# A change to a kernel

A Trainium2 kernel in raw Bass. Each change is traced through the code before it is run; then its result is given, and at the end why.

## The inputs

From the reference program:

~~~python
kernel_name = 'mk_seq_preln_d1_jaxref_r8_b95a69'
~~~

The reference program's inputs, by name, type and shape:

~~~text
L0_attn_x: float32 [4, 512, 128]
L0_attn_ln_g: float32 [128]
L0_attn_ln_b: float32 [128]
L0_attn_W_in: float32 [128, 512]
L0_attn_conv_w: float32 [256, 4]
L0_attn_conv_b: float32 [256]
L0_attn_W_xp: float32 [256, 40]
L0_attn_W_dt: float32 [8, 256]
L0_attn_b_dt: float32 [256]
L0_attn_A_log: float32 [256, 16]
L0_attn_D_param: float32 [256]
L0_attn_W_out: float32 [256, 128]
L0_attn_res_scale: float32 [1]
L0_ffn_t_emb: float32 [4, 128]
L0_ffn_sw1: float32 [128, 256]
L0_ffn_sb1: float32 [256]
L0_ffn_sw3: float32 [128, 256]
L0_ffn_sb3: float32 [256]
L0_ffn_sw2: float32 [256, 128]
L0_ffn_sb2: float32 [128]
L0_ffn_w1: float32 [8, 128, 128]
L0_ffn_b1: float32 [8, 128]
L0_ffn_w2: float32 [8, 128, 128]
L0_ffn_b2: float32 [8, 128]
~~~

## The kernel

This version passes the check below. Parts that the changes do not touch are left out, as marked.

~~~python
import concourse.bass as bass
from concourse import mybir
from contextlib import ExitStack
SEQS, T, D = 4, 512, 128
E, N, R, TAPS = 256, 16, 8, 4
HALF = 2
CH = T // 128
EXPERTS, CLASS = 8, T // 8
HID = 256
VECS = 2 + 5 * HALF + EXPERTS
EPS = 1e-5
KEEP = T + TAPS - 1
STATES = 2
# ... lines 14 to 49 stand in the diff
    return [next(j for j in range(8) if experts_of(j)[k] == e) for k in range(2)]
def build(nc, x, ln_g, ln_b, W_in, conv_w, conv_b, W_xp, W_dt, b_dt, A_log, D_param, W_out, res_scale,
          sw1, sb1, sw3, sb3, sw2, sb2, w1, b1, w2, b2, route, out):
    f32, bf16 = mybir.dt.float32, mybir.dt.bfloat16
    ALU, ACT = mybir.AluOpType, mybir.ActivationFunctionType
    USES = bank_uses()
    b_scratch = nc.dram_tensor("b_scratch", (SEQS, N, T), f32, kind="Internal").ap()
    with ExitStack() as ctx:
        def sb(name, shape, dt=f32):
            return ctx.enter_context(nc.sbuf_tensor(name, shape, dt))
        def ps(name, shape):
            return ctx.enter_context(nc.psum_tensor(name, shape, f32))
        def sem(name):
            return ctx.enter_context(nc.semaphore(name))
        ident = sb("ident", [128, 128])
        csel = sb("csel", [SPLIT, N, 128], bf16)
        vec_rows, cols = sb("vec_rows", [VECS, 128]), sb("cols", [128, VECS])
        g_col, b_col = cols[:, 0:1], cols[:, 1:2]
        cb_col, dtb_col, d_col, sb1_col, sb3_col = (cols[:, 2 + 2 * i:4 + 2 * i] for i in range(5))
        b1_col = cols[:, 12:VECS]
        w_in = sb("w_in", [128, 2 * E])
        w_conv = sb("w_conv", [128, TAPS, E])
        xp_in = sb("xp_in", [128, HALF, R + 2 * N])
        w_xp = sb("w_xp", [128, HALF, ROWS])
        w_dt = sb("w_dt", [ROWS, E])
        a_log, a_exp, a_neg = sb("a_log", [128, HALF, N]), sb("a_exp", [128, HALF, N]), sb("a_neg", [128, HALF, N])
        w_out = sb("w_out", [128, HALF, D])
        rs_col = sb("rs_col", [128, 1])
        w_s1, w_s3, w_s2 = sb("w_s1", [128, HID]), sb("w_s3", [128, HID]), sb("w_s2", [128, HALF, D])
# ... lines 79 to 92 stand in the diff
        crest = sb("crest", [SPLIT, T])
        cmid = sb("cmid", [SPLIT, T], bf16)
        bexp, brelu, bln, bcor = (sb(n, [128, HALF, T]) for n in ("bexp", "brelu", "bln", "bcor"))
        dt, wdt = sb("dt", [128, 2, HALF, T]), sb("wdt", [128, 2, HALF, T])
        bbc = sb("bbc", [128, RING * STATES, T])
# ... lines 98 to 103 stand in the diff
        x1, x1b = sb("x1", [128, CH, D]), sb("x1b", [128, CH, D])
        xn2, xT = sb("xn2", [128, CH, D]), sb("xT", [128, T])
        hs1, hs = sb("hs1", [128, HALF, T]), sb("hs", [128, HALF, T])
        he = sb("he", [128, EXPERTS, 2 * CLASS])
        fo, res = sb("fo", [128, T]), sb("res", [128, 2, CH, D])
        decay = [ps(f"decay{i}", [128, T]) for i in range(3)]
        cbc = ps("cbc", [128, T])
        yacc = ps("yacc", [128, HALF, T])
        bank = [ps(f"bank{i}", [128, T]) for i in range(2)]
        x_in = [sem(f"x_in{b}") for b in range(SEQS)]
        in_vecs, in_w_in, in_w_mid, in_w_scan, in_w_ffn = (
# ... lines 115 to 122 stand in the diff
        b_out = sem("b_out")
        bbc_in = [sem(f"bbc_in{i}") for i in range(RING)]
        babs_ok, brelu_ok, bexp_ok, bln_ok = (sem(n) for n in ("babs_ok", "brelu_ok", "bexp_ok", "bln_ok"))
        bcor_ok, bcor2_ok, bsum_ok, dt_ok, wdt_ok = (sem(n) for n in ("bcor_ok", "bcor2_ok", "bsum_ok", "dt_ok", "wdt_ok"))
        filled = sem("filled")
        freed = [sem(f"freed{i}") for i in range(2)]
        decay_ok, drive_ok, scan_ok, hc_ok, cbc_ok, yacc_ok = (
            sem(n) for n in ("decay_ok", "drive_ok", "scan_ok", "hc_ok", "cbc_ok", "yacc_ok"))
        yd_ok, yg_ok, x1_ok, x1b_ok, xn2_ok, xT_ok = (sem(n) for n in ("yd_ok", "yg_ok", "x1_ok", "x1b_ok", "xn2_ok", "xT_ok"))
        hs1_ok, hs_ok, he_ok, fo_ok, res_ok = (sem(n) for n in ("hs1_ok", "hs_ok", "he_ok", "fo_ok", "res_ok"))
# ... lines 133 to 138 stand in the diff
            for b in range(SEQS):
                for jj in range(2):
                    sp.dma_start(xin[64 * jj:64 * jj + 64, b], tokens(x[b])[jj]).then_inc(x_in[b], 16)
                if b == 0:
                    sp.dma_start(w_in[:, :], W_in).then_inc(in_w_in, 16)
                    sp.dma_start(taps.rearrange("p e k -> p (e k)"),
                                 conv_w.rearrange("e k -> (e k)").partition_broadcast(128)).then_inc(in_w_in, 16)
# ... lines 146 to 152 left out
            def load_b(g):
                b, n = divmod(g, N)
                if g >= RING * STATES:
                    sp.wait_ge(drive_ok, g + STATES - RING * STATES)
                at = g % (RING * STATES)
# ... lines 158 to 169 stand in the diff
                    sp.wait_ge(b_out, 16 * (b + 1))
# ... lines 171 to 177 stand in the diff
                        sp.dma_start(tokens(out[b])[jj], res[64 * jj:64 * jj + 64, b % 2]).then_inc(stored, 16)
# ... lines 179 to 185 stand in the diff
                pool.wait_ge(pool_chain, chain[0])
# ... lines 187 to 208 stand in the diff
                if n == 0:
                    pool.wait_ge(wdt_ok, b + 1)
                if g % STATES == 0:
                    pool.wait_ge(bbc_in[g // STATES % RING], 16 * (g // STATES // RING + 1))
                if g >= 3:
                    pool.wait_ge(scan_ok, 2 * (g - 2))
# ... lines 215 to 223 stand in the diff
                                                      fill=1.0, base=-q, pattern=[[-1, N], [0, 128]],
                                                      channel_multiplier=1)
                        if q == ROW_C[-1]:
# ... lines 227 to 290 stand in the diff
            for i, vec in enumerate((ln_g, ln_b, conv_b, b_dt, D_param, sb1, sb3, b1)):
                row = i if i < 2 else 2 * i - 2
                src = vec if len(vec.shape) == 2 else vec.rearrange("(h p) -> h p", p=128)
                act.dma_start(vec_rows[row:row + src.shape[0], :], src).then_inc(in_vecs, 16)
# ... lines 295 to 322 stand in the diff
                        decays(g + 1)
                elif s == "cols":
# ... lines 325 to 377 stand in the diff
                        fn(bexp[:, hf], m[:, :], ACT.Abs, bias=dtb_col[:, hf:hf + 1]).then_inc(babs_ok, 1)
# ... lines 379 to 386 stand in the diff
                    act.wait_ge(fac2_ok, b + 1)
                    if b >= 1:
# ... lines 389 to 425 stand in the diff
            def accumulate(g):
                b, n = divmod(g, N)
                pe.wait_ge(hc_ok, g + 1)
                if n == 0 and b >= 1:
                    pe.wait_ge(yd_ok, 2 * b)
# ... lines 431 to 437 stand in the diff
                    g = N * b + n
                    if n == 0:
                        if b == 0:
                            pe.wait_ge(const_ok, 2)
                        pe.wait_ge(low_ok, b + 1)
                        pe.wait_ge(mid_ok, 2 * (b + 1))
                    if g >= 1:
                        pe.wait_ge(hc_ok, g)
                    mm(cbc[:, :], csel[:, n, :], cparts[:, b % 2], start=True, stop=True).then_inc(cbc_ok, 1)
                    if n >= 1:
                        accumulate(g - 1)
# ... lines 449 to 487 stand in the diff
                    for hf in range(HALF):
                        ins = mm(m[0:ROWS, :], w_xp[:, hf, :], u2[:, b % 2, hf], start=(hf == 0), stop=(hf == 1))
                    ins.then_inc(filled, 1)
# ... lines 491 to 503 stand in the diff
                            ins = mm(m[:, c * D:(c + 1) * D], yg[:, hf, c * 128:(c + 1) * 128], w_out[:, hf, :],
# ... lines 505 to 543 stand in the diff
                    ins.then_inc(filled, 1)
# ... lines 545 to 552 stand in the diff
                for c in range(CH):
                    v.bn_stats(out=stat[:, b, c, :], in_=src[:, c, :]).then_inc(stat_ok, 1)
                for c in range(CH):
# ... lines 556 to 562 stand in the diff
                    g = N * b + n
                    dve.wait_ge(drive_ok, g + 1)
                    for hf in range(HALF):
                        r = 2 * g + hf
                        dve.wait_ge(decay_ok, r + 1)
                        v.tensor_tensor_scan(h[:, g % 2, hf, :], decay[r % 3][:, :], drive[:, g % 3, hf], 0.0,
# ... lines 569 to 574 stand in the diff
                                    in1=cbc[:, :].unsqueeze(1).broadcast_to([128, HALF, T]),
                                    op=ALU.mult).then_inc(hc_ok, 1)
# ... lines 577 to 608 stand in the diff
                    v.tensor_scalar(bcor[:, :, :], bexp[:, :, :], 1.0, 1.0, ALU.add, ALU.subtract).then_inc(bcor_ok, 1)
                    dve.wait_ge(bcor_ok, b + 1)
                    v.tensor_tensor(out=bcor[:, :, :], in0=bexp[:, :, :], in1=bcor[:, :, :],
                                    op=ALU.subtract).then_inc(bcor2_ok, 1)
                elif s == "y":
                    dve.wait_ge(yacc_ok, N * (b + 1))
# ... lines 615 to 637 stand in the diff
                                           op0=ALU.add, op1=ALU.mult).then_inc(hs_ok, 1)
# ... lines 639 to 645 stand in the diff
                    v.scalar_tensor_tensor(out=res[:, b % 2].rearrange("p c d -> p (c d)"), in0=m[:, :], scalar=0.5,
                                           in1=x1b[:, :, :].rearrange("p c d -> p (c d)"),
                                           op0=ALU.mult, op1=ALU.add).then_inc(res_ok, 1)
                    dve.wait_ge(res_ok, b + 1)
                    dve.sem_inc(freed[k], 1)
# ... lines 651 to 654 left out
def kernel(**inputs):
    import numpy as _np
    import concourse.bacc as _bacc
    from concourse import mybir as _mybir
# ... lines 659 to 667 left out
        at = slice(64 * (j % 2), 64 * (j % 2) + 64)
# ... lines 669 to 677 left out
~~~

## The check

Each version is built for the chip and then run in the instruction-level simulator with its race detector on. The run must end, and the outputs must be finite and agree with the reference within bounds. A version can fail by a data race, a semaphore race, a deadlock, NaN or inf, wrong values, a read of memory that it has not written, or a refusal by the build. The simulator fills memory that was never written with NaN and refuses most reads of bytes that still belong to an earlier tile.

## Change 1, to the kernel above

~~~diff
--- before.py
+++ after.py
@@ -14,36 +14,49 @@
 RING = 6
 AHEAD = 8
 ROW_C, ROW_B, ROW_DT, ROWS, SPLIT = (0, 32, 64), 16, 96, 104, 96
-PROJ_STEPS = ["ln1", "xn", "tr1", "u0", "u1", "z0", "z1", "xd", "dt"]
-FFN_STEPS = ["y", "wo", "ln2", "xn2", "tr2", "s0", "s1", "g0", "g1", "eu0", "eu1", "fo", "bt"]
-PROJ_AT = {0: ["ln1"], 1: ["xn"], 2: ["tr1"], 3: ["u0", "u1"], 5: ["z0", "z1"], 7: ["xd"], 9: ["dt"]}
-FFN_AT = {0: ["y"], 2: ["wo"], 3: ["ln2"], 4: ["xn2", "tr2"], 6: ["s0", "s1"], 8: ["g0", "g1"],
-          10: ["eu0"], 11: ["eu1"], 12: ["fo"], 14: ["bt"]}
-BANKS_OF = {"tr1": 1, "u0": 1, "u1": 1, "z0": 1, "z1": 1, "xd": 1, "dt": 2, "wo": 1, "tr2": 1,
-            "s0": 1, "s1": 1, "g0": 1, "g1": 1, "eu0": 1, "eu1": 1, "fo": 1, "bt": 1, "bias": 1, "cols": 1}
-def order():
-    yield ("cols", 0)
-    for s in PROJ_STEPS:
-        yield (s, 0)
-    yield ("bias", 0)
+FIRST = {
+    "PE": [("cols", 0), ("tr1", 0), ("u0a", 0), ("u0b", 0), ("u1a", 0), ("u1b", 0), ("xd", 0), ("dt", 0), ("z0", 0),
+           ("z1", 0), ("tr1", 1), ("tr1", 2), ("tr1", 3), ("bias", 0)],
+    "ACT": [("cols", 0), ("xn", 0), ("tr1", 0), ("xn", 1), ("u0", 0), ("u1", 0), ("xd", 0), ("relu", 0), ("exp", 0),
+            ("ln", 0), ("mid", 0), ("z0", 0), ("z1", 0), ("tr1", 1), ("tr1", 2), ("tr1", 3), ("xres", 0)],
+    "DVE": [("ln1", 0), ("weights", 0), ("cols", 0), ("ln1", 1), ("ln1", 2), ("ln1", 3), ("cor", 0), ("sum", 0),
+            ("dt", 0), ("wdt", 0), ("bias", 0)],
+    "POOL": [("fac1", 0), ("fac1", 1), ("csel", 0), ("rest", 0), ("low", 0)],
+    "SP": [("b_out", 0)],
+}
+PROJ = {
+    "PE": {0: ["u0a"], 1: ["u0b"], 3: ["u1a"], 4: ["u1b"], 5: ["z0", "z1"], 6: ["xd"], 7: ["dt"]},
+    "ACT": {2: ["u0"], 5: ["u1"], 6: ["z0", "z1"], 7: ["xd"], 8: ["relu", "exp"], 10: ["ln", "mid"], 12: ["xres"]},
+    "DVE": {9: ["cor"]},
+    "POOL": {8: ["rest"], 11: ["sum"], 12: ["dt"], 13: ["wdt"], 14: ["low"]},
+    "SP": {7: ["b_out"]},
+}
+FFN = {
+    "PE": {0: ["y"], 2: ["wo"], 6: ["tr2"], 8: ["s0", "s1"], 9: ["g0", "g1"], 10: ["eu0", "eu1"], 11: ["fo0"],
+           12: ["fo1"], 13: ["fo2"], 15: ["bt"]},
+    "ACT": {5: ["xn2"], 7: ["tr2"], 9: ["s0", "s1"], 11: ["eu0", "eu1"], 14: ["fo"]},
+    "DVE": {0: ["y"], 3: ["wo", "ln2"], 10: ["g0", "g1"], 15: ["bt"]},
+    "POOL": {1: ["gate"], 4: ["fac2"], 5: ["x1b"]},
+    "SP": {15: ["store"]},
+}
+LOW_AFTER = next(n for n, steps in PROJ["POOL"].items() if "low" in steps)
+OPENS = {"cols": ["cols"], "bias": ["bias"], "tr1": ["tr1"], "u0a": ["u0"], "u1a": ["u1"], "z0": ["z0"], "z1": ["z1"],
+         "xd": ["xd"], "dt": ["dt0", "dt1"], "wo": ["wo"], "tr2": ["tr2"], "s0": ["s0"], "s1": ["s1"], "g0": ["g0"],
+         "g1": ["g1"], "eu0": ["eu0"], "eu1": ["eu1"], "fo0": ["fo"], "bt": ["bt"]}
+def order(engine):
+    yield from FIRST[engine]
     for b in range(SEQS):
         for n in range(N):
             yield ("unit", b, n)
             if b > 0:
-                for s in FFN_AT.get(n, []):
-                    yield (s, b - 1)
+                yield from ((s, b - 1) for s in FFN[engine].get(n, []))
             if b < SEQS - 1:
-                for s in PROJ_AT.get(n, []):
-                    yield (s, b + 1)
-    for s in FFN_STEPS:
-        yield (s, SEQS - 1)
+                yield from ((s, b + 1) for s in PROJ[engine].get(n, []))
+    for n in range(N):
+        yield from ((s, SEQS - 1) for s in FFN[engine].get(n, []))
 def bank_uses():
-    uses, at = {}, 0
-    for item in order():
-        if item[0] in BANKS_OF:
-            uses[item] = list(range(at, at + BANKS_OF[item[0]]))
-            at += BANKS_OF[item[0]]
-    return uses
+    names = [(name, item[1]) for item in order("PE") if item[0] in OPENS for name in OPENS[item[0]]]
+    return {name: u for u, name in enumerate(names)}
 def experts_of(j):
     return [(11 * j + 7919 * k) % EXPERTS for k in range(2)]
 def classes_of(e):
@@ -79,14 +92,12 @@
         w_e1, w_e2h = sb("w_e1", [128, EXPERTS, 128]), sb("w_e2h", [128, EXPERTS, 128])
         bias_rows, route_sb = sb("bias_rows", [EXPERTS + 1, D]), sb("route_sb", [EXPERTS + 1, CH, 128])
         bias_tok = sb("bias_tok", [128, CH, D])
-        k_eps, k_mhalf, k_one, k_mone = (sb(n, [128, CH]) for n in ("k_eps", "k_mhalf", "k_one", "k_mone"))
+        k_eps, k_mhalf, k_one, k_mone = (sb(n, [128, SEQS, CH]) for n in ("k_eps", "k_mhalf", "k_one", "k_mone"))
         xin = sb("xin", [128, SEQS, CH, D])
         stat1, stat2 = sb("stat1", [128, SEQS, CH, 6]), sb("stat2", [128, SEQS, CH, 6])
         mv1, mv2 = sb("mv1", [128, SEQS, CH, 2]), sb("mv2", [128, SEQS, CH, 2])
-        tiny = sb("tiny", [128, SEQS, 16, CH])
-        xn = sb("xn", [128, CH, D])
-        xres = sb("xres", [128, 2, CH, D])
-        xnT = sb("xnT", [128, 2, KEEP])
+        tiny = sb("tiny", [128, 16, SEQS, CH])
+        xnT = sb("xnT", [128, SEQS, KEEP])
         u2, gz = sb("u2", [128, 2, HALF, T]), sb("gz", [128, 2, HALF, T])
         small = sb("small", [ROWS, 2, T])
         cparts = sb("cparts", [SPLIT, 2, T], bf16)
@@ -98,6 +109,7 @@
         drive = sb("drive", [128, 3, HALF, T])
         h = sb("h", [128, 2, HALF, T])
         hc = sb("hc", [128, 2, HALF, T])
+        xn = hc[:, :, :, :].rearrange("p r h t -> p (r h t)").rearrange("p (b c d) -> p b c d", b=SEQS, c=CH)
         yd, yg = sb("yd", [128, HALF, T]), sb("yg", [128, HALF, T])
         taps = yd[:, :, :].rearrange("p h t -> p (h t)").rearrange("p (e k) -> p e k", k=TAPS)
         w_e2 = yg[:, :, :].rearrange("p h t -> p (h t)").rearrange("p (e c) -> p e c", e=EXPERTS)
@@ -115,8 +127,8 @@
             sem(n) for n in ("in_vecs", "in_w_in", "in_w_mid", "in_w_scan", "in_w_ffn"))
         const_ok, pad_ok, conv_ok, xpz_ok, xpw_ok = (sem(n) for n in ("const_ok", "pad_ok", "conv_ok", "xpz_ok", "xpw_ok"))
         a_ok, aneg_ok, e2h_ok, bias_ok, cols_ok = (sem(n) for n in ("a_ok", "aneg_ok", "e2h_ok", "bias_ok", "cols_ok"))
-        stat1_ok, mv1_ok, fac1_ok, stat2_ok, mv2_ok, fac2_ok = (
-            sem(n) for n in ("stat1_ok", "mv1_ok", "fac1_ok", "stat2_ok", "mv2_ok", "fac2_ok"))
+        stat1_ok, mv1_ok, fac1_ok, facr_ok, stat2_ok, mv2_ok, fac2_ok = (
+            sem(n) for n in ("stat1_ok", "mv1_ok", "fac1_ok", "facr_ok", "stat2_ok", "mv2_ok", "fac2_ok"))
         pool_chain = sem("pool_chain")
         xn_ok, xres_ok, xnT_ok, u2_ok, gz_ok = (sem(n) for n in ("xn_ok", "xres_ok", "xnT_ok", "u2_ok", "gz_ok"))
         small_ok, hi_ok, rest_ok, mid_ok, low_ok = (sem(n) for n in ("small_ok", "hi_ok", "rest_ok", "mid_ok", "low_ok"))
@@ -133,6 +145,20 @@
         stored = sem("stored")
         def tokens(v):
             return v.rearrange("(i c jj) d -> jj i c d", c=CH, jj=2)
+        def softplus_end(eng, on, s, b):
+            if s == "sum":
+                eng.wait_ge(bln_ok, b + 1)
+                eng.wait_ge(brelu_ok, 2 * (b + 1))
+                on.tensor_tensor(out=bln[:, :, :], in0=bln[:, :, :], in1=brelu[:, :, :], op=ALU.add).then_inc(bsum_ok, 1)
+            elif s == "dt":
+                eng.wait_ge(bcor2_ok, b + 1)
+                eng.wait_ge(bsum_ok, b + 1)
+                on.tensor_tensor(out=dt[:, b % 2], in0=bln[:, :, :], in1=bcor[:, :, :], op=ALU.add).then_inc(dt_ok, 1)
+            else:
+                eng.wait_ge(dt_ok, b + 1)
+                if b == 0:
+                    eng.wait_ge(u2_ok, 2)
+                on.tensor_tensor(out=wdt[:, b % 2], in0=dt[:, b % 2], in1=u2[:, b % 2], op=ALU.mult).then_inc(wdt_ok, 1)
         block = ctx.enter_context(nc.Block())
         @block.sync
         def _(sp):
@@ -158,12 +184,12 @@
                 sp.dma_start(bbc[:, at:at + STATES, :].rearrange("p n t -> p (n t)"),
                              b_scratch[b, n:n + STATES, :].rearrange("n t -> (n t)").partition_broadcast(128))\
                   .then_inc(bbc_in[g // STATES % RING], 16)
-            for item in order():
+            for item in order("SP"):
                 if item[0] == "unit":
                     g = N * item[1] + item[2] + AHEAD
                     if g % STATES == 0 and g < N * SEQS:
                         load_b(g)
-                if item[0] == "xd":
+                if item[0] == "b_out":
                     b = item[1]
                     sp.wait_ge(small_ok, b + 1)
                     sp.dma_start(b_scratch[b], small[ROW_B:ROW_B + N, b % 2, :]).then_inc(b_out, 16)
@@ -171,7 +197,7 @@
                     if b == 0:
                         for g in range(0, AHEAD, STATES):
                             load_b(g)
-                if item[0] == "bt":
+                if item[0] == "store":
                     b = item[1]
                     sp.wait_ge(res_ok, b + 1)
                     for jj in range(2):
@@ -179,7 +205,7 @@
             sp.wait_ge(stored, 32 * SEQS)
         @block.gpsimd
         def _(pool):
-            chain = [0]
+            chain, tt = [0], nc.gpsimd.tensor_tensor
             def link(ins):
                 chain[0] += 1
                 ins.then_inc(pool_chain, 1)
@@ -187,22 +213,19 @@
             pool.dma_start(xp_in[:, :, :], W_xp.rearrange("(h p) r -> p h r", p=128)).then_inc(in_w_mid, 16)
             pool.dma_start(w_dt[ROW_DT:ROWS, :], W_dt).then_inc(in_w_mid, 16)
             pool.dma_start(a_log[:, :, :], A_log.rearrange("(h p) n -> p h n", p=128)).then_inc(in_w_scan, 16)
-            nc.gpsimd.memset(k_eps[:, :], EPS)
-            nc.gpsimd.memset(k_mhalf[:, :], -0.5)
-            nc.gpsimd.memset(k_one[:, :], 1.0)
-            nc.gpsimd.memset(k_mone[:, :], -1.0)
+            nc.gpsimd.memset(k_eps[:, :, :], EPS)
+            nc.gpsimd.memset(k_mhalf[:, :, :], -0.5)
+            nc.gpsimd.memset(k_one[:, :, :], 1.0)
+            nc.gpsimd.memset(k_mone[:, :, :], -1.0)
             link(nc.gpsimd.memset(ident[:, :], 0.0))
             nc.gpsimd.affine_select(out=ident[:, :], in_=ident[:, :], compare_op=ALU.not_equal, fill=1.0, base=0,
                                     pattern=[[-1, 128]], channel_multiplier=1).then_inc(const_ok, 1)
-            nc.gpsimd.memset(xnT[:, 0, 0:TAPS - 1], 0.0)
-            nc.gpsimd.memset(xnT[:, 1, 0:TAPS - 1], 0.0).then_inc(pad_ok, 1)
-            def factors(step, b, mv, k):
-                f = [tiny[:, b, k + i, :] for i in range(8)]
-                mean, var = mv[:, b, :, 0], mv[:, b, :, 1]
-                tt = nc.gpsimd.tensor_tensor
-                link(tt(out=f[0], in0=var, in1=k_eps[:, :], op=ALU.add))
-                link(tt(out=f[1], in0=f[0], in1=k_mhalf[:, :], op=ALU.pow))
-                link(tt(out=f[2], in0=mean, in1=k_mone[:, :], op=ALU.mult))
+            nc.gpsimd.memset(xnT[:, :, 0:TAPS - 1], 0.0).then_inc(pad_ok, 1)
+            def factors(mv, seqs, k):
+                f = [tiny[:, k + i, seqs, :] for i in range(8)]
+                link(tt(out=f[0], in0=mv[:, seqs, :, 1], in1=k_eps[:, seqs, :], op=ALU.add))
+                link(tt(out=f[1], in0=f[0], in1=k_mhalf[:, seqs, :], op=ALU.pow))
+                link(tt(out=f[2], in0=mv[:, seqs, :, 0], in1=k_mone[:, seqs, :], op=ALU.mult))
                 return f
             def unit(g):
                 b, n = divmod(g, N)
@@ -215,9 +238,15 @@
                 nc.gpsimd.tensor_tensor(out=drive[:, g % 3], in0=wdt[:, b % 2],
                                         in1=bbc[:, g % (RING * STATES), :].unsqueeze(1).broadcast_to([128, HALF, T]),
                                         op=ALU.mult).then_inc(drive_ok, 1)
-            tt = nc.gpsimd.tensor_tensor
-            for item in order():
-                if item[0] == "bias":
+            for item in order("POOL"):
+                s, b = item[0], item[1]
+                if s == "unit":
+                    g = N * b + item[2]
+                    if g == 0:
+                        unit(0)
+                    if g + 1 < N * SEQS:
+                        unit(g + 1)
+                elif s == "csel":
                     link(nc.gpsimd.memset(csel[:, :, :], 0.0))
                     for q in ROW_C:
                         ins = nc.gpsimd.affine_select(out=csel[:, :, :], in_=csel[:, :, :], compare_op=ALU.not_equal,
@@ -227,64 +256,49 @@
                             ins.then_inc(const_ok, 1)
                         else:
                             link(ins)
-                elif item[0] == "unit":
-                    g = N * item[1] + item[2]
-                    if g == 0:
-                        unit(0)
-                    if item[2] < N - 1:
-                        unit(g + 1)
-                elif item[0] == "ln1":
-                    b = item[1]
-                    pool.wait_ge(mv1_ok, CH * (b + 1))
-                    f = factors("ln1", b, mv1, 0)
+                elif s == "fac1":
+                    seqs = slice(0, 1) if b == 0 else slice(1, SEQS)
+                    pool.wait_ge(mv1_ok, CH if b == 0 else CH * SEQS)
+                    f = factors(mv1, seqs, 0)
                     link(tt(out=f[3], in0=f[1], in1=f[1], op=ALU.mult))
-                    link(tt(out=f[4], in0=f[3], in1=mv1[:, b, :, 1], op=ALU.mult))
-                    link(tt(out=f[5], in0=f[4], in1=k_eps[:, :], op=ALU.add))
-                    link(tt(out=f[6], in0=f[5], in1=k_mhalf[:, :], op=ALU.pow))
+                    link(tt(out=f[4], in0=f[3], in1=mv1[:, seqs, :, 1], op=ALU.mult))
+                    link(tt(out=f[5], in0=f[4], in1=k_eps[:, seqs, :], op=ALU.add))
+                    link(tt(out=f[6], in0=f[5], in1=k_mhalf[:, seqs, :], op=ALU.pow))
                     link(tt(out=f[7], in0=f[6], in1=f[1], op=ALU.mult))
-                    tt(out=tiny[:, b, 12, :], in0=f[7], in1=f[2], op=ALU.mult)
-                    tt(out=tiny[:, b, 13, :], in0=f[1], in1=k_one[:, :], op=ALU.add)
-                    tt(out=tiny[:, b, 14, :], in0=f[1], in1=f[2], op=ALU.mult).then_inc(fac1_ok, 1)
-                elif item[0] == "ln2":
-                    b = item[1]
+                    tt(out=tiny[:, 12, seqs, :], in0=f[7], in1=f[2], op=ALU.mult).then_inc(fac1_ok, 1)
+                    tt(out=tiny[:, 13, seqs, :], in0=f[1], in1=k_one[:, seqs, :], op=ALU.add)
+                    tt(out=tiny[:, 14, seqs, :], in0=f[1], in1=f[2], op=ALU.mult).then_inc(facr_ok, 1)
+                elif s == "rest":
+                    pool.wait_ge(hi_ok, b + 1)
+                    tt(out=crest[:, :], in0=small[0:SPLIT, b % 2], in1=cparts[:, b % 2],
+                       op=ALU.subtract).then_inc(rest_ok, 1)
+                elif s == "low":
+                    pool.wait_ge(rest_ok, b + 1)
+                    if b > 0:
+                        pool.wait_ge(drive_ok, N * (b - 1) + LOW_AFTER + 2)
+                    pool.wait_ge(mid_ok, 2 * (b + 1))
+                    tt(out=cparts[64:96, b % 2], in0=crest[64:96, :], in1=cmid[64:96, :],
+                       op=ALU.subtract).then_inc(low_ok, 1)
+                    pool.wait_ge(low_ok, b + 1)
+                elif s in ("sum", "dt", "wdt"):
+                    softplus_end(pool, nc.gpsimd, s, b)
+                elif s == "gate":
+                    pool.wait_ge(yd_ok, 2 * (b + 1))
+                    if b == 0:
+                        pool.wait_ge(e2h_ok, 1)
+                    if b >= 1:
+                        pool.wait_ge(x1_ok, b)
+                    tt(out=yg[:, :, :], in0=yd[:, :, :], in1=gz[:, b % 2], op=ALU.mult).then_inc(yg_ok, 1)
+                elif s == "fac2":
                     pool.wait_ge(mv2_ok, CH * (b + 1))
-                    f = factors("ln2", b, mv2, 8)
+                    f = factors(mv2, slice(b, b + 1), 8)
                     tt(out=f[3], in0=f[1], in1=f[2], op=ALU.mult).then_inc(fac2_ok, 1)
+                elif s == "x1b":
                     if b == 0:
                         pool.wait_ge(bias_ok, 1)
                     if b >= 1:
                         pool.wait_ge(res_ok, b)
                     tt(out=x1b[:, :, :], in0=x1[:, :, :], in1=bias_tok[:, :, :], op=ALU.add).then_inc(x1b_ok, 1)
-                elif item[0] == "xd":
-                    b = item[1]
-                    pool.wait_ge(hi_ok, b + 1)
-                    tt(out=crest[:, :], in0=small[0:SPLIT, b % 2], in1=cparts[:, b % 2],
-                       op=ALU.subtract).then_inc(rest_ok, 1)
-                    pool.wait_ge(rest_ok, b + 1)
-                    pool.wait_ge(mid_ok, 2 * (b + 1))
-                    tt(out=cparts[64:96, b % 2], in0=crest[64:96, :], in1=cmid[64:96, :],
-                       op=ALU.subtract).then_inc(low_ok, 1)
-                    pool.wait_ge(low_ok, b + 1)
-                elif item[0] == "dt":
-                    b = item[1]
-                    pool.wait_ge(bln_ok, b + 1)
-                    pool.wait_ge(brelu_ok, 2 * (b + 1))
-                    tt(out=bln[:, :, :], in0=bln[:, :, :], in1=brelu[:, :, :], op=ALU.add).then_inc(bsum_ok, 1)
-                    pool.wait_ge(bcor2_ok, b + 1)
-                    pool.wait_ge(bsum_ok, b + 1)
-                    tt(out=dt[:, b % 2], in0=bln[:, :, :], in1=bcor[:, :, :], op=ALU.add).then_inc(dt_ok, 1)
-                    pool.wait_ge(dt_ok, b + 1)
-                    tt(out=wdt[:, b % 2], in0=dt[:, b % 2], in1=u2[:, b % 2], op=ALU.mult).then_inc(wdt_ok, 1)
-                elif item[0] == "y":
-                    b = item[1]
-                    pool.wait_ge(yd_ok, 2 * (b + 1))
-                    if b >= 1:
-                        pool.wait_ge(x1_ok, b)
-                    tt(out=yg[:, :, :].rearrange("p h (j i) -> p h j i", i=CLASS),
-                       in0=yd[:, :, :].rearrange("p h (i j) -> p h j i", i=CLASS),
-                       in1=gz[:, b % 2].rearrange("p h (i j) -> p h j i", i=CLASS), op=ALU.mult).then_inc(yg_ok, 1)
-                if item[0] == "unit" and item[2] == N - 1 and item[1] < SEQS - 1:
-                    unit(N * (item[1] + 1))
         @block.scalar
         def _(act):
             fn = nc.scalar.activation
@@ -295,28 +309,28 @@
             act.dma_start(bias_rows[0:EXPERTS, :], b2).then_inc(in_w_ffn, 16)
             act.dma_start(bias_rows[EXPERTS:EXPERTS + 1, :], sb2.rearrange("(o d) -> o d", o=1)).then_inc(in_w_ffn, 16)
             act.dma_start(route_sb[:, :, :], route).then_inc(in_w_ffn, 16)
-            def full(item, k=0):
-                u = USES[item][k]
+            def full(step, b):
+                u = USES[step, b]
                 act.wait_ge(filled, u + 1)
                 return bank[u % 2], u % 2
+            def log_exp():
+                nc.scalar.preload_act_table_set("natural_log_exp_and_others")
             def decays(g):
                 b, n = divmod(g, N)
                 if n == 0:
                     act.wait_ge(dt_ok, b + 1)
-                    nc.scalar.preload_act_table_set("natural_log_exp_and_others")
                 for hf in range(HALF):
                     r = 2 * g + hf
                     if r >= 3:
                         act.wait_ge(scan_ok, r - 2)
                     fn(decay[r % 3][:, :], dt[:, b % 2, hf, :], ACT.Exp,
                        scale=a_neg[:, hf, n:n + 1]).then_inc(decay_ok, 1)
-            def log_exp():
-                nc.scalar.preload_act_table_set("natural_log_exp_and_others")
-            for item in order():
+            for item in order("ACT"):
                 s, b = item[0], item[1]
                 if s == "unit":
                     g = N * b + item[2]
                     if g == 0:
+                        log_exp()
                         act.wait_ge(aneg_ok, 1)
                         decays(0)
                     if g + 1 < N * SEQS:
@@ -325,53 +339,63 @@
                     act.wait_ge(in_w_scan, 16)
                     fn(a_exp[:, :, :], a_log[:, :, :], ACT.Exp).then_inc(a_ok, 1)
                 elif s == "xn":
-                    act.wait_ge(fac1_ok, b + 1)
+                    for q in ([0] if b == 0 else range(1, SEQS)):
+                        act.wait_ge(fac1_ok, min(q, 1) + 1)
+                        for c in range(CH):
+                            ins = fn(xn[:, q, c, :], xin[:, q, c, :], ACT.Identity,
+                                     scale=tiny[:, 7, q, c:c + 1], bias=tiny[:, 12, q, c:c + 1])
+                        ins.then_inc(xn_ok, 1)
+                elif s == "xres":
+                    act.wait_ge(facr_ok, min(b, 1) + 1)
+                    if b == 0:
+                        act.wait_ge(xn_ok, SEQS)
                     for c in range(CH):
-                        ins = fn(xn[:, c, :], xin[:, b, c, :], ACT.Identity,
-                                 scale=tiny[:, b, 7, c:c + 1], bias=tiny[:, b, 12, c:c + 1])
-                    ins.then_inc(xn_ok, 1)
+                        ins = fn(xin[:, b, c, :], xin[:, b, c, :], ACT.Identity,
+                                 scale=tiny[:, 13, b, c:c + 1], bias=tiny[:, 14, b, c:c + 1])
+                    ins.then_inc(xres_ok, 1)
                 elif s == "tr1":
-                    m, k = full(item)
+                    m, k = full("tr1", b)
                     if b == 0:
                         act.wait_ge(cols_ok, 1)
-                    fn(xnT[:, b % 2, TAPS - 1:].rearrange("p (i j) -> p j i", i=CLASS),
-                       m[:, :].rearrange("p (j i) -> p j i", i=CLASS), ACT.Identity,
-                       scale=g_col[:, :], bias=b_col[:, :]).then_inc(xnT_ok, 1)
+                    fn(xnT[:, b, TAPS - 1:].rearrange("p (i j) -> p j i", j=8),
+                       m[:, :].rearrange("p (j i) -> p j i", j=8), ACT.Identity,
+                       scale=g_col, bias=b_col).then_inc(xnT_ok, 1)
                     act.wait_ge(xnT_ok, b + 1)
                     act.sem_inc(freed[k], 1)
                 elif s in ("u0", "u1"):
-                    m, k = full(item)
+                    m, k = full(s, b)
                     hf = int(s[1])
                     if b >= 2:
                         act.wait_ge(yd_ok, 2 * (b - 1))
                     fn(u2[:, b % 2, hf], m[:, :], ACT.Silu, bias=cb_col[:, hf:hf + 1]).then_inc(u2_ok, 1)
+                    if b > 0:
+                        log_exp()
                     act.wait_ge(u2_ok, 2 * b + hf + 1)
                     act.sem_inc(freed[k], 1)
                 elif s in ("z0", "z1"):
-                    m, k = full(item)
+                    m, k = full(s, b)
                     hf = int(s[1])
                     if b >= 2:
                         act.wait_ge(yg_ok, b - 1)
-                    fn(gz[:, b % 2, hf], m[:, :], ACT.Silu).then_inc(freed[k], 1)
+                    fn(gz[:, b % 2, hf].rearrange("p (j i) -> p j i", j=8),
+                       m[:, :].rearrange("p (i j) -> p j i", j=8), ACT.Silu).then_inc(freed[k], 1)
+                    if b > 0 and hf == 1:
+                        log_exp()
                 elif s == "xd":
-                    m, k = full(item)
+                    m, k = full(s, b)
                     fn(small[:, b % 2], m[0:ROWS, :], ACT.Identity).then_inc(small_ok, 1)
                     act.wait_ge(small_ok, b + 1)
                     act.sem_inc(freed[k], 1)
                     fn(cparts[:, b % 2], small[0:SPLIT, b % 2], ACT.Identity).then_inc(hi_ok, 1)
+                elif s == "mid":
                     act.wait_ge(rest_ok, b + 1)
                     fn(cparts[32:64, b % 2], crest[32:64, :], ACT.Identity).then_inc(mid_ok, 1)
                     fn(cmid[64:96, :], crest[64:96, :], ACT.Identity).then_inc(mid_ok, 1)
-                    if b >= 2:
-                        act.wait_ge(x1_ok, b - 1)
-                    for c in range(CH):
-                        ins = fn(xres[:, b % 2, c, :], xin[:, b, c, :], ACT.Identity,
-                                 scale=tiny[:, b, 13, c:c + 1], bias=tiny[:, b, 14, c:c + 1])
-                    ins.then_inc(xres_ok, 1)
-                elif s == "dt":
-                    log_exp()
+                elif s == "relu":
+                    if b == 0:
+                        log_exp()
                     for hf in range(HALF):
-                        m, k = full(item, hf)
+                        m, k = full(f"dt{hf}", b)
                         if b >= 1:
                             act.wait_ge(bcor2_ok, b)
                             act.wait_ge(dt_ok, b)
@@ -379,8 +403,10 @@
                         fn(brelu[:, hf], m[:, :], ACT.Relu, bias=dtb_col[:, hf:hf + 1]).then_inc(brelu_ok, 1)
                         act.wait_ge(brelu_ok, 2 * b + hf + 1)
                         act.sem_inc(freed[k], 1)
+                elif s == "exp":
                     act.wait_ge(babs_ok, 2 * (b + 1))
                     fn(bexp[:, :, :], bexp[:, :, :], ACT.Exp, scale=-1.0).then_inc(bexp_ok, 1)
+                elif s == "ln":
                     act.wait_ge(bexp_ok, b + 1)
                     fn(bln[:, :, :], bexp[:, :, :], ACT.Ln, bias=1.0).then_inc(bln_ok, 1)
                 elif s == "xn2":
@@ -389,37 +415,41 @@
                         act.wait_ge(xT_ok, b)
                     for c in range(CH):
                         ins = fn(xn2[:, c, :], x1[:, c, :], ACT.Identity,
-                                 scale=tiny[:, b, 9, c:c + 1], bias=tiny[:, b, 11, c:c + 1])
+                                 scale=tiny[:, 9, b, c:c + 1], bias=tiny[:, 11, b, c:c + 1])
                     ins.then_inc(xn2_ok, 1)
                 elif s == "tr2":
-                    m, k = full(item)
+                    m, k = full(s, b)
                     fn(xT[:, :], m[:, :], ACT.Identity).then_inc(xT_ok, 1)
                     act.wait_ge(xT_ok, b + 1)
                     act.sem_inc(freed[k], 1)
                 elif s in ("s0", "s1"):
-                    m, k = full(item)
+                    m, k = full(s, b)
                     hf = int(s[1])
                     fn(hs1[:, hf], m[:, :], ACT.Silu, bias=sb1_col[:, hf:hf + 1]).then_inc(hs1_ok, 1)
+                    if hf == 1 and b < SEQS - 1:
+                        log_exp()
                     act.wait_ge(hs1_ok, 2 * b + hf + 1)
                     act.sem_inc(freed[k], 1)
                 elif s in ("eu0", "eu1"):
-                    m, k = full(item)
+                    m, k = full(s, b)
                     for i in range(4):
                         e = 4 * int(s[2]) + i
                         ins = fn(he[:, e, :], m[:, i * 128:(i + 1) * 128], ACT.Gelu, bias=b1_col[:, e:e + 1])
                     ins.then_inc(he_ok, 1)
+                    if s == "eu1" and b < SEQS - 1:
+                        log_exp()
                     act.wait_ge(he_ok, 2 * b + int(s[2]) + 1)
                     act.sem_inc(freed[k], 1)
                 elif s == "fo":
-                    m, k = full(item)
+                    m, k = full(s, b)
                     fn(fo[:, :], m[:, :], ACT.Identity).then_inc(fo_ok, 1)
                     act.wait_ge(fo_ok, b + 1)
                     act.sem_inc(freed[k], 1)
         @block.tensor
         def _(pe):
             mm = nc.tensor.matmul
-            def take(item, k=0):
-                u = USES[item][k]
+            def take(step, b):
+                u = USES[step, b]
                 if u >= 2:
                     pe.wait_ge(freed[u % 2], u // 2)
                 return bank[u % 2]
@@ -431,7 +461,7 @@
                 for hf in range(HALF):
                     ins = mm(yacc[:, hf, :], ident[:, :], hc[:, g % 2, hf], start=(n == 0), stop=(n == N - 1))
                 ins.then_inc(yacc_ok, 1)
-            for item in order():
+            for item in order("PE"):
                 s, b = item[0], item[1]
                 if s == "unit":
                     n = item[2]
@@ -449,39 +479,41 @@
                 elif s == "cols":
                     pe.wait_ge(const_ok, 1)
                     pe.wait_ge(in_vecs, 16 * 8)
-                    nc.tensor.transpose(take(item)[:, 0:VECS], vec_rows[:, :], ident[0:VECS, 0:VECS]).then_inc(filled, 1)
+                    nc.tensor.transpose(take(s, b)[:, 0:VECS], vec_rows[:, :], ident[0:VECS, 0:VECS]).then_inc(filled, 1)
                 elif s == "bias":
                     pe.wait_ge(in_w_ffn, 16 * 10)
-                    m = take(item)
+                    m = take(s, b)
                     for c in range(CH):
                         ins = mm(m[:, c * D:(c + 1) * D], route_sb[:, c, :], bias_rows[:, :], start=True, stop=True)
                     ins.then_inc(filled, 1)
                 elif s == "tr1":
-                    m = take(item)
+                    m = take(s, b)
                     if b == 0:
                         pe.wait_ge(const_ok, 1)
                     pe.wait_ge(xn_ok, b + 1)
                     for c in range(CH):
-                        ins = nc.tensor.transpose(m[:, c * 128:(c + 1) * 128], xn[:, c, :], ident[:, :])
+                        ins = nc.tensor.transpose(m[:, c * 128:(c + 1) * 128], xn[:, b, c, :], ident[:, :])
                     ins.then_inc(filled, 1)
-                elif s in ("u0", "u1"):
-                    m = take(item)
+                elif s in ("u0a", "u0b", "u1a", "u1b"):
                     hf = int(s[1])
-                    if b == 0 and hf == 0:
-                        pe.wait_ge(conv_ok, 1)
-                        pe.wait_ge(pad_ok, 1)
-                    pe.wait_ge(xnT_ok, b + 1)
-                    for k in range(TAPS):
-                        ins = mm(m[:, :], w_conv[:, k, hf * 128:(hf + 1) * 128], xnT[:, b % 2, k:k + T],
+                    m = take(s[:2], b) if s[2] == "a" else bank[USES[s[:2], b] % 2]
+                    if s == "u0a":
+                        if b == 0:
+                            pe.wait_ge(conv_ok, 1)
+                            pe.wait_ge(pad_ok, 1)
+                        pe.wait_ge(xnT_ok, b + 1)
+                    for k in ((0, 1) if s[2] == "a" else (2, 3)):
+                        ins = mm(m[:, :], w_conv[:, k, hf * 128:(hf + 1) * 128], xnT[:, b, k:k + T],
                                  start=(k == 0), stop=(k == TAPS - 1))
-                    ins.then_inc(filled, 1)
+                    if s[2] == "b":
+                        ins.then_inc(filled, 1)
                 elif s in ("z0", "z1"):
-                    m = take(item)
+                    m = take(s, b)
                     hf = int(s[1])
-                    mm(m[:, :], w_in[:, E + hf * 128:E + (hf + 1) * 128], xnT[:, b % 2, TAPS - 1:],
+                    mm(m[:, :], w_in[:, E + hf * 128:E + (hf + 1) * 128], xnT[:, b, TAPS - 1:],
                        start=True, stop=True).then_inc(filled, 1)
                 elif s == "xd":
-                    m = take(item)
+                    m = take(s, b)
                     if b == 0:
                         pe.wait_ge(xpw_ok, 9 + 1)
                     pe.wait_ge(u2_ok, 2 * (b + 1))
@@ -491,13 +523,13 @@
                 elif s == "dt":
                     pe.wait_ge(small_ok, b + 1)
                     for hf in range(HALF):
-                        m = take(item, hf)
+                        m = take(f"dt{hf}", b)
                         mm(m[:, :], w_dt[ROW_DT:ROWS, hf * 128:(hf + 1) * 128], small[ROW_DT:ROWS, b % 2],
                            start=True, stop=True).then_inc(filled, 1)
                 elif s == "y":
                     accumulate(N * b + N - 1)
                 elif s == "wo":
-                    m = take(item)
+                    m = take(s, b)
                     pe.wait_ge(yg_ok, b + 1)
                     for c in range(CH):
                         for hf in range(HALF):
@@ -505,39 +537,43 @@
                                      start=(hf == 0), stop=(hf == 1))
                     ins.then_inc(filled, 1)
                 elif s == "tr2":
-                    m = take(item)
+                    m = take(s, b)
                     pe.wait_ge(xn2_ok, b + 1)
                     for c in range(CH):
                         ins = nc.tensor.transpose(m[:, c * 128:(c + 1) * 128], xn2[:, c, :], ident[:, :])
                     ins.then_inc(filled, 1)
                 elif s in ("s0", "s1", "g0", "g1"):
-                    m = take(item)
+                    m = take(s, b)
                     hf = int(s[1])
                     pe.wait_ge(xT_ok, b + 1)
                     w = w_s1 if s[0] == "s" else w_s3
                     mm(m[:, :], w[:, hf * 128:(hf + 1) * 128], xT[:, :], start=True, stop=True).then_inc(filled, 1)
                 elif s in ("eu0", "eu1"):
-                    m = take(item)
+                    m = take(s, b)
                     for i in range(4):
                         e = 4 * int(s[2]) + i
                         for k, j in enumerate(classes_of(e)):
                             ins = mm(m[:, i * 128 + k * CLASS:i * 128 + (k + 1) * CLASS], w_e1[:, e, :],
                                      xT[:, j * CLASS:(j + 1) * CLASS], start=True, stop=True)
                     ins.then_inc(filled, 1)
-                elif s == "fo":
-                    m = take(item)
+                elif s == "fo0":
+                    m = take("fo", b)
                     pe.wait_ge(hs_ok, 2 * (b + 1))
                     mm(m[:, :], w_s2[:, 0, :], hs[:, 0], start=True, stop=False)
+                elif s == "fo1":
+                    m = bank[USES["fo", b] % 2]
                     pe.wait_ge(he_ok, 2 * (b + 1))
                     if b == 0:
                         pe.wait_ge(e2h_ok, 1)
                     for e in range(EXPERTS):
                         for k, j in enumerate(classes_of(e)):
                             mm(m[:, j * CLASS:(j + 1) * CLASS], w_e2h[:, e, :],
-                                     he[:, e, k * CLASS:(k + 1) * CLASS], start=False, stop=False)
+                               he[:, e, k * CLASS:(k + 1) * CLASS], start=False, stop=False)
+                elif s == "fo2":
+                    m = bank[USES["fo", b] % 2]
                     mm(m[:, :], w_s2[:, 1, :], hs[:, 1], start=False, stop=True).then_inc(filled, 1)
                 elif s == "bt":
-                    m = take(item)
+                    m = take(s, b)
                     pe.wait_ge(fo_ok, b + 1)
                     for c in range(CH):
                         ins = nc.tensor.transpose(m[:, c * 128:(c + 1) * 128], fo[:, c * 128:(c + 1) * 128], ident[:, :])
@@ -545,8 +581,8 @@
         @block.vector
         def _(dve):
             v = nc.vector
-            def full(item, k=0):
-                u = USES[item][k]
+            def full(step, b):
+                u = USES[step, b]
                 dve.wait_ge(filled, u + 1)
                 return bank[u % 2], u % 2
             def stats(src, stat, mv, stat_ok, mv_ok, b):
@@ -556,7 +592,7 @@
                     dve.wait_ge(stat_ok, CH * b + c + 1)
                     v.bn_aggr(out=mv[:, b, c, :], in_=stat[:, b, c, :]).then_inc(mv_ok, 1)
             v.memset(w_xp[:, :, :], 0.0).then_inc(xpz_ok, 1)
-            for item in order():
+            for item in order("DVE"):
                 s, b = item[0], item[1]
                 if s == "unit":
                     n = item[2]
@@ -569,6 +605,8 @@
                                              ALU.mult, ALU.add).then_inc(scan_ok, 1)
                     dve.wait_ge(scan_ok, 2 * g + 2)
                     dve.wait_ge(cbc_ok, g + 1)
+                    if g == 0:
+                        dve.wait_ge(xnT_ok, SEQS)
                     if g >= 2:
                         dve.wait_ge(yacc_ok, g - 1)
                     v.tensor_tensor(out=hc[:, g % 2], in0=h[:, g % 2],
@@ -577,32 +615,34 @@
                 elif s == "ln1":
                     dve.wait_ge(x_in[b], 32)
                     stats(xin[:, b], stat1, mv1, stat1_ok, mv1_ok, b)
-                    if b == 0:
-                        dve.wait_ge(in_w_in, 32)
-                        for k in range(TAPS):
-                            ins = v.tensor_tensor(out=w_conv[:, k, :], in0=w_in[:, 0:E], in1=taps[:, :, k], op=ALU.mult)
-                        ins.then_inc(conv_ok, 1)
-                        dve.wait_ge(in_w_mid, 32)
-                        dve.wait_ge(xpz_ok, 1)
-                        for hf in range(HALF):
-                            for q in ROW_C:
-                                v.tensor_copy(w_xp[:, hf, q:q + N], xp_in[:, hf, R + N:R + 2 * N]).then_inc(xpw_ok, 1)
-                            v.tensor_copy(w_xp[:, hf, ROW_B:ROW_B + N], xp_in[:, hf, R:R + N]).then_inc(xpw_ok, 1)
-                            v.tensor_copy(w_xp[:, hf, ROW_DT:ROWS], xp_in[:, hf, 0:R]).then_inc(xpw_ok, 1)
-                        dve.wait_ge(a_ok, 1)
-                        v.tensor_scalar(a_neg[:, :, :], a_exp[:, :, :], -1.0, None, ALU.mult).then_inc(aneg_ok, 1)
+                elif s == "weights":
+                    dve.wait_ge(in_w_in, 32)
+                    for k in range(TAPS):
+                        ins = v.tensor_tensor(out=w_conv[:, k, :], in0=w_in[:, 0:E], in1=taps[:, :, k], op=ALU.mult)
+                    ins.then_inc(conv_ok, 1)
+                    dve.wait_ge(in_w_mid, 32)
+                    dve.wait_ge(xpz_ok, 1)
+                    for hf in range(HALF):
+                        for q in ROW_C:
+                            v.tensor_copy(w_xp[:, hf, q:q + N], xp_in[:, hf, R + N:R + 2 * N]).then_inc(xpw_ok, 1)
+                        v.tensor_copy(w_xp[:, hf, ROW_B:ROW_B + N], xp_in[:, hf, R:R + N]).then_inc(xpw_ok, 1)
+                        v.tensor_copy(w_xp[:, hf, ROW_DT:ROWS], xp_in[:, hf, 0:R]).then_inc(xpw_ok, 1)
+                    dve.wait_ge(a_ok, 1)
+                    v.tensor_scalar(a_neg[:, :, :], a_exp[:, :, :], -1.0, None, ALU.mult).then_inc(aneg_ok, 1)
                 elif s == "cols":
-                    m, k = full(item)
+                    m, k = full(s, b)
                     v.tensor_copy(cols[:, :], m[:, 0:VECS]).then_inc(cols_ok, 1)
                     dve.wait_ge(cols_ok, 1)
                     dve.sem_inc(freed[k], 1)
                 elif s == "bias":
-                    m, k = full(item)
+                    m, k = full(s, b)
                     v.tensor_copy(bias_tok[:, :, :].rearrange("p c d -> p (c d)"), m[:, :]).then_inc(bias_ok, 1)
                     dve.wait_ge(bias_ok, 1)
                     dve.sem_inc(freed[k], 1)
                     v.tensor_scalar(w_e2h[:, :, :], w_e2, 0.5, None, ALU.mult).then_inc(e2h_ok, 1)
-                elif s == "dt":
+                elif s in ("sum", "dt", "wdt"):
+                    softplus_end(dve, v, s, b)
+                elif s == "cor":
                     dve.wait_ge(bexp_ok, b + 1)
                     if b >= 1:
                         dve.wait_ge(dt_ok, b)
@@ -615,23 +655,26 @@
                     if b >= 1:
                         dve.wait_ge(yg_ok, b)
                     for hf in range(HALF):
-                        v.scalar_tensor_tensor(out=yd[:, hf], in0=u2[:, b % 2, hf], scalar=d_col[:, hf:hf + 1],
-                                               in1=yacc[:, hf, :], op0=ALU.mult, op1=ALU.add).then_inc(yd_ok, 1)
+                        v.scalar_tensor_tensor(out=yd[:, hf].rearrange("p (j i) -> p j i", j=8),
+                                               in0=u2[:, b % 2, hf].rearrange("p (i j) -> p j i", j=8),
+                                               scalar=d_col[:, hf:hf + 1],
+                                               in1=yacc[:, hf, :].rearrange("p (i j) -> p j i", j=8),
+                                               op0=ALU.mult, op1=ALU.add).then_inc(yd_ok, 1)
                 elif s == "wo":
-                    m, k = full(item)
+                    m, k = full(s, b)
                     dve.wait_ge(xres_ok, b + 1)
                     if b >= 1:
                         dve.wait_ge(xn2_ok, b)
                         dve.wait_ge(x1b_ok, b)
                     v.scalar_tensor_tensor(out=x1[:, :, :].rearrange("p c d -> p (c d)"), in0=m[:, :], scalar=rs_col[:, :],
-                                           in1=xres[:, b % 2].rearrange("p c d -> p (c d)"),
+                                           in1=xin[:, b].rearrange("p c d -> p (c d)"),
                                            op0=ALU.mult, op1=ALU.add).then_inc(x1_ok, 1)
                     dve.wait_ge(x1_ok, b + 1)
                     dve.sem_inc(freed[k], 1)
                 elif s == "ln2":
                     stats(x1, stat2, mv2, stat2_ok, mv2_ok, b)
                 elif s in ("g0", "g1"):
-                    m, k = full(item)
+                    m, k = full(s, b)
                     hf = int(s[1])
                     dve.wait_ge(hs1_ok, 2 * b + hf + 1)
                     v.scalar_tensor_tensor(out=hs[:, hf], in0=m[:, :], scalar=sb3_col[:, hf:hf + 1], in1=hs1[:, hf],
@@ -639,7 +682,7 @@
                     dve.wait_ge(hs_ok, 2 * b + hf + 1)
                     dve.sem_inc(freed[k], 1)
                 elif s == "bt":
-                    m, k = full(item)
+                    m, k = full(s, b)
                     dve.wait_ge(x1b_ok, b + 1)
                     if b >= 2:
                         dve.wait_ge(stored, 32 * (b - 1))
~~~

### Trace

1. The diff, hunk by hunk.
- Schedule: a single `order()` becomes per-engine `FIRST`, `PROJ`, `FFN`. `bank_uses` numbers bank uses from the PE list, and `OPENS` names them.
- Tiles: `k_*` and `tiny` are reshaped, `xn` and `xres` are dropped, and `xnT` becomes `[128, SEQS, KEEP]`. `xn` becomes a view of `hc`.
- Semaphores: `facr_ok` is new.
- `softplus_end` is shared: DVE runs it for b=0, Pool afterwards.
- SP: `b_out` and `store` steps.
- Pool: batched `factors`; `rest`, `low`, `gate`, `fac2` and `x1b` are split; unit(g+1) is always issued.
- ACT: `xn` for all sequences up front, `xres` in place in `xin`, permuted `gz`, moved table preloads, `xd`/`mid` and `relu`/`exp`/`ln` split.
- PE: `u0`/`u1` split into a/b, `fo` split into three.
- DVE: `weights` split out, permuted `yd`, an `xnT_ok` wait at g=0, `wo` reads `xin`.

2. Space. `xn` frees 2048 B and `xres` 8192 B per partition (2·4·128·4). `xnT` adds 2·515·4 = 4120 B and `k_*` adds 192 B. `tiny` keeps 256 floats. The total shrinks.

3. Does `xn` over `hc` collide? `hc` has 2·2·512 = 2048 floats and `xn` has 4·4·128 = 2048. ACT writes `xn[:, q]`, `xn_ok` reaches 4, PE `tr1` b waits `xn_ok` b+1, and ACT then increments `xnT_ok` to b+1. The first `hc` write, g=0, follows `dve.wait_ge(xnT_ok, SEQS)`, so all four transposes have been read. g=1 follows on the same engine.

4. Does in-place `xres` destroy `xin` early? The readers are DVE stats and ACT `xn`. `facr_ok` 1 follows mv1 of b=0, and 2 follows `mv1_ok` 16. For b=0 `act.wait_ge(xn_ok, SEQS)` covers the `xn` reads, and later b come after it on ACT. `wo` waits `xres_ok` b+1. Rows 13 and 14 are both issued before `facr_ok`'s increment on the last of them.

5. Factors. fac1 b=0 uses slice 0:1, and b=1 uses 1:4 with `mv1_ok` 16; the operands are all `[128,3,4]`. `xn` reads rows 7 and 12: row 7 is linked and row 12 carries `fac1_ok`. fac2 uses rows 8 to 11, which touch neither 7 nor 12 to 14.

6. Bank numbering. FIRST gives cols 0, tr1 1, u0 2, u1 3, xd 4, dt0 5, dt1 6, z0 7, z1 8, tr1 9–11, bias 12. `bias` waits `freed[0]` 6, met by uses 0, 2, 4, 6, 8, 10, all released by DVE `cols` or by ACT before its first unit. Is a second bank opened between `u0a` and `u0b`? In the loop u0 spans n=0–1, u1 3–4 and fo 11–13, and no other opener falls inside, so `filled` rises in use order. The intervening cbc and yacc matmuls target other banks, so the bits that start=True cleared stay as needed; the Trainium skill's PSUM page confines that clear to the output's own bank.

7. Does the startup deadlock? DVE `weights` needs `a_ok` (ACT's first step) and the input DMAs. `xpw_ok` reaches 2·5 = 10. DVE `ln1` 1–3 need only `x_in`; they let Pool `fac1` 1 proceed, then ACT `xn` 1, then u0, u1, xd, relu, exp, ln. Pool `rest` needs `hi_ok`, and ACT `mid` needs `rest_ok`. DVE cor, sum, dt and wdt need only those ACT steps, and DVE `bias` needs PE after tr1 3. No cycle.

8. Middle trip, b=1. PE unit n needs DVE unit n-1; DVE unit n needs PE unit n, ACT unit n-1 and Pool unit n-1; ACT unit n needs DVE's first scan of n. Uses run u0, wo, u1, z0, z1, tr2, xd, dt0, dt1, s0, s1, g0, g1, eu0, eu1, fo, bt. z1 at PE 5 waits for u1, freed at ACT 5. tr2 at 6 waits for z0, freed at ACT 6. dt0 at 7 waits for tr2, at ACT 7, and `small_ok`, also ACT 7. s0 at 8 waits for dt0 at ACT 8, g0 at 9 for s0 at ACT 9, eu0 at 10 for g0 at DVE 10, fo0 at 11 for eu0 at ACT 11. Each producer's unit needs only PE's unit of the same n, already issued ahead of the step.

9. Other engines, same trip. DVE `cor` 9 waits on ACT 8; Pool `sum` 11 on ACT 10; Pool `dt` 12 on DVE 9. Pool `wdt` 13 precedes unit(16(b+1)), issued at step 15, so its own wait is met. SP `b_out` 7 precedes the load at n=8. `low` waits `drive_ok` N(b-1)+16, which is 16 for b=1; unit(15) was issued at n=14, so exactly 16 exist. The tail runs the FFN in the same order with b=3 and closes alike.

10. Mixed incrementers: `bsum_ok`, `dt_ok`, `wdt_ok` come from DVE at b=0 and then Pool. Could Pool's increment overtake? Pool's unit(0) waits `wdt_ok` 1, which follows DVE's three operations, before Pool's first `sum`. Closed.

11. Reuse. `dt[b%2]` at b=2: Pool has waited `scan_ok` 2·(16+11), past every decay of b=0. `bexp`, `brelu`, `bln`: `relu` waits `bcor2_ok` b and `dt_ok` b. `u2` waits `yd_ok` 2(b-1), `gz` waits `yg_ok` b-1. `cmid` and `crest`: `low_ok` and `mid_ok` of the previous b precede `rest`. `yg` aliases `w_e2`; `gate` at b=0 waits `e2h_ok`. `wdt` reads `u2` after `u2_ok` 2, or through the `bln_ok` chain.

12. Layout. `gz` and `yd` are both written at j·64+i from i·8+j, and `yg` multiplies flat, so the earlier order of `yg` is kept. `yd` has one PSUM input, and Pool touches only SBUF. `xnT` pads for all four b are covered by one memset with `pad_ok`.

13. Tables. Every Silu or Gelu run that precedes an Exp or Ln ends in `log_exp()`: u0, u1 and z1 for b>0, s1 and eu1 for b<3, `relu` at b=0 and g==0. The Trainium skill's ScalarE page says cheap functions sit in every set, so Identity, Abs and Relu need no switch.

14. Forecast. The riskiest access is the g=0 write of `hc` over `xn`, closed by `dve.wait_ge(xnT_ok, SEQS)`; next is `xres` in `xin`, closed by `facr_ok` and `xn_ok`. No printed line leaves a fault open, so a pass is expected.

Verdict before the run: it passes the check (chance of passing: 85 in 100).

### Result

The version passed the check.

## Why change 1 passed

A near version failed with a data race:

~~~text
RaceCondition: Serialization hazard (Pool instruction with Q7 core 4 reading SBUF partitions 64-79 then Pool instruction with Q7 core 0 reading SBUF partitions 64-79): the earlier instruction is Pool instruction #63 and engine Pool is only synchronized with Pool instructions through #60 when the current instruction issues; two Q7 cores both reading, or both writing, the same 16 SBUF partitions at the same time can corrupt data and hang the Pool engine (seen on trn2 hardware). Make the Pool engine wait for the earlier instruction's completion before it issues the current one.
Earlier instruction:
[cut]
~~~

From that version to this one:

~~~diff
--- before.py
+++ after.py
@@ -40,4 +40,5 @@
     "SP": {15: ["store"]},
 }
+LOW_AFTER = next(n for n, steps in PROJ["POOL"].items() if "low" in steps)
 OPENS = {"cols": ["cols"], "bias": ["bias"], "tr1": ["tr1"], "u0a": ["u0"], "u1a": ["u1"], "z0": ["z0"], "z1": ["z1"],
          "xd": ["xd"], "dt": ["dt0", "dt1"], "wo": ["wo"], "tr2": ["tr2"], "s0": ["s0"], "s1": ["s1"], "g0": ["g0"],
@@ -274,4 +275,6 @@
                 elif s == "low":
                     pool.wait_ge(rest_ok, b + 1)
+                    if b > 0:
+                        pool.wait_ge(drive_ok, N * (b - 1) + LOW_AFTER + 2)
                     pool.wait_ge(mid_ok, 2 * (b + 1))
                     tt(out=cparts[64:96, b % 2], in0=crest[64:96, :], in1=cmid[64:96, :],
~~~

The tightest place is `low`. Its operands are `crest[64:96, :]`, `cmid[64:96, :]` and `cparts[64:96, b % 2]`. Counted from that start, Q7 core 0 takes partitions 64-79. A full-height `drive` multiply starts at 0, so core 4 takes 64-79. Two cores reading the same 16 partitions is the hazard that the message states.

Before the change, `rest` stood directly ahead of `low`, and `pool.wait_ge(rest_ok, b + 1)` covered it. Now `rest` runs at n=8 and `low` at n=14, so `rest_ok` says nothing of the multiplies issued between. The nearest is unit(16(b-1)+15), issued at n=14. The added `pool.wait_ge(drive_ok, N * (b - 1) + LOW_AFTER + 2)` asks for 16(b-1)+16, exactly that unit's count.

The near version lacked only this wait and its constant. Its message reports core 4, then core 0, on 64-79, with Pool synchronized through #60 against #63. The pair is likely that multiply and `low`. At b=0, `rest` still directly precedes `low`. Afterwards `pool.wait_ge(low_ok, b + 1)` holds back the next multiply. The run supports this in the simulator; the chip was not run. The deciding rule comes from the message.

The trace in hindsight. Step 9 came nearest: it counted 16 for `drive_ok` at b=1, correctly, but only to show that the wait can be met. No step asked why `low` needs it, so the Q7 overlap was left unexamined, and step 14 ranked `hc` over `xn` as riskiest instead.

Step 2 is false: "`xres` 8192 B". The product 2·4·128·4 is 4096. Freed space is 2048 + 4096 = 6144 B against 4120 + 192 = 4312 B added, so the total still shrinks, by 1832 B.

The pass settles, for the simulator, the doubts over bank order, the aliased `hc`, in-place `xin` and startup deadlock.

To carry over. When a Pool instruction on a partition slice that does not start at 0 is moved away from its predecessor, check that a wait covers the completion of the full-height Pool instruction now in front of it.
